# A change to a kernel

A Trainium2 kernel in raw Bass. Each change is traced through the code before it is run; then its result is given, and at the end why.

## The inputs

From the reference program:

~~~python
kernel_name = 'mk_cond_seq_d2_seqx_r2_79ede9'
~~~

The reference program's inputs, by name, type and shape:

~~~text
x: float32 [64, 128, 512]
cond_2048: float32 [64, 1024]
mask_BxSx1_fk1: float32 [64, 128, 1]
mask_BxS_ff1: float32 [64, 128]
L0_cond_ln_w: float32 [512]
L0_cond_ln_b: float32 [512]
L0_cond_Wq: float32 [512, 512]
L0_cond_bq: float32 [512]
L0_cond_Wk: float32 [512, 512]
L0_cond_bk: float32 [512]
L0_cond_Wv: float32 [512, 512]
L0_cond_bv: float32 [512]
L0_cond_W_emb: float32 [1024, 1024]
L0_cond_b_emb: float32 [1024]
L0_cond_ln2_w: float32 [512]
L0_cond_ln2_b: float32 [512]
L0_cond_W_out: float32 [512, 512]
L0_cond_b_out: float32 [512]
L1_cond_norm_w: float32 [512]
L1_cond_norm_b: float32 [512]
L1_cond_q_w: float32 [512, 512]
L1_cond_q_b: float32 [512]
L1_cond_k_w: float32 [512, 512]
L1_cond_k_b: float32 [512]
L1_cond_v_w: float32 [512, 512]
L1_cond_v_b: float32 [512]
L1_cond_emb_w: float32 [1024, 1024]
L1_cond_emb_b: float32 [1024]
L1_cond_sb_norm_w: float32 [512]
L1_cond_sb_norm_b: float32 [512]
L1_cond_out_w: float32 [512, 512]
L1_cond_out_b: float32 [512]
~~~

## The kernel

This version passes the check below. Parts that the changes do not touch are left out, as marked.

~~~python
from contextlib import ExitStack
from itertools import islice, zip_longest
import concourse.bass as bass
from concourse import mybir
F32 = mybir.dt.float32
F32R = mybir.dt.float32r
ALU = mybir.AluOpType
ACT = mybir.ActivationFunctionType
AX_X = mybir.AxisListType.X
P = 128
PAIR = 2
RING = 3
# ... lines 13 to 16 left out
def seq(per, pair, k):
    return pair * per + k
# ... lines 19 to 25 left out
def build(nc, T, out):
    x_d, cond_d = T["x"], T["cond_2048"]
    B, S, D = x_d.shape
    TE = cond_d.shape[1]
    NP = B // PAIR
    C = D // P
    H0, H1 = 8, 16
    HC = H1 // C
# ... lines 34 to 39 left out
    with root:
# ... lines 41 to 44 left out
        ps = [root.enter_context(nc.psum_tensor(f"bank{i}", [P, 512], F32)) for i in range(8)]
# ... lines 46 to 48 left out
        m.ident = sb("ident", [P, P])
# ... lines 50 to 87 left out
        m.rows = sb("rows", [P, D + RING * PAIR * P], F32R)
# ... lines 89 to 96 left out
        at = 0
# ... lines 98 to 112 left out
        s1 = {n: sem("l1_" + n) for n in (
            "stats", "var", "var_eps", "rstd", "xn", "xT_ps", "xT_hi", "xT_lo", "masks", "v_bias",
            "x_biased", "qk_ps", "k", "q", "masks_in", "v_ps", "v", "s_ps", "top", "prob", "pT_ps", "pT",
# ... lines 116 to 118 left out
        e = [{n: sem(f"l{l}_emb_{n}") for n in ("in0", "in1", "in2", "in3", "ps", "rows", "T_ps", "scale",
# ... lines 120 to 123 left out
        emb = [Embedding(nc, e[l], emb_w[l], m.cond_T, m.half_gain[:, l], m.half_shift[:, l], m.ident,
# ... lines 125 to 129 left out
        second = layer1(nc, m, s0, s1, ps, T, emb[1], x1_d, out, x_in[1], mask_d, vec_rows, vcol, B, NP, D, C, HC,
                        H1, D1)
        layer0(nc, root, m, s0, s1, ps, T, emb[0], opening, second, x_d, x1_d, x_in[0], mask_d, B, NP, D, C, H0, D0)
def first_steps(nc, m, s, ps, T, sem, emb, x_d, x_in, mask_d, vec_rows, vcol, B, D, C, KE):
    Q, K, V, O = range(4)
# ... lines 135 to 147 left out
    half = C * D
    raw = [t.rearrange("p (c d) -> p c d", c=C)
           for t in (m.heads[:, half:2 * half], m.heads[:, 0:half], m.gates[:], m.ends[:])]
    key_bias = m.rows[:, 0:D]
    mask_rows = m.rows[:, D:].rearrange("p (r f) -> p r f", r=RING)
# ... lines 153 to 180 left out
    def sync(sp):
        for dst, src in loads:
            sp.dma_start(dst, src).then_inc(small_in, 16)
# ... lines 184 to 190 left out
        for dst, src in loads2:
            sp.dma_start(dst, src).then_inc(small_in2, 16)
        sp.wait_ge(mask_step, 6)
        for n, part in enumerate((mask_hi, mask_lo)):
# ... lines 195 to 200 left out
    def gpsimd(pool):
        nc.gpsimd.memset(m.ident[:], 0.0).then_inc(made, 1)
        pool.wait_ge(made, ZEROED)
        nc.gpsimd.affine_select(out=m.ident[:], in_=m.ident[:], compare_op=ALU.not_equal, fill=1.0, base=0,
# ... lines 205 to 233 left out
    def scalar(act):
# ... lines 235 to 256 left out
        for pair in range(2):
            for n, rows in enumerate((mask_hi, mask_lo)):
                r = 64 + 32 * n
                act.dma_start(f32(mask_rows[r:r + 1, pair, :]).rearrange("o (b t) -> o b t", b=PAIR),
                              f32(rows[pair * PAIR:(pair + 1) * PAIR, 0, :])).then_inc(s["masks_in"], 16)
# ... lines 262 to 282 left out
    def vector(dve):
# ... lines 284 to 309 left out
        nc.vector.reduce_sum(m.chunk_of[:], m.ident[:].rearrange("p (a r) -> p r a", a=4), AX_X)\
# ... lines 311 to 347 left out
    def tensor(pe):
        def part(k):
            n = PARTS[k]
            pe.wait_ge(raw_in[n], 16)
            for c in range(C):
                last = nc.tensor.matmul(ps[PART_BANKS[k]][32 * c:32 * c + 32, :],
                                        vcol("L0_cond_ln_b", c).broadcast_to([P, 32]), raw[n][:, c, :], start=True,
                                        stop=True, tile_position=(0, 32 * c))
# ... lines 356 to 362 left out
        nc.tensor.transpose(ps[4][:, 0:2 * C], vec_in, m.ident[0:2 * C, 0:2 * C]).then_inc(vec_ps, 1)
        for n in range(2):
            last = nc.tensor.transpose(ps[5][:, n * B:(n + 1) * B], mask_in[:, n, :], m.ident[0:B, 0:B])
        last.then_inc(mask_ps, 1)
        pe.wait_ge(mask_step, 4)
        nc.tensor.transpose(ps[2][:, 0:B], mask_in[:, 1, :], m.ident[0:B, 0:B]).then_inc(mask_ps, 1)
        pe.wait_ge(vec_ready, 2)
        part(0)
        for b in range(PAIR):
            pe.wait_ge(s["xn"], b + 1)
            for c in range(C):
                last = nc.tensor.transpose(ps[X_BANKS[b]][:, c * P:(c + 1) * P], m.xn[:, b, c * P:(c + 1) * P],
                                           m.ident[:])
# ... lines 376 to 387 left out
        for k in range(KE):
            last = nc.tensor.transpose(ps[6][:, k * B:(k + 1) * B], cond_tanh[:, k * P:(k + 1) * P], m.ident[0:B, 0:B])
        last.then_inc(cond_ps, 1)
        pe.wait_ge(small_in2, 16 * len(loads2))
        rest = n_vec - 2 * C
        nc.tensor.transpose(ps[7][:, 0:rest], vec_in2, m.ident[0:rest, 0:rest]).then_inc(vec_ps, 1)
        pe.wait_ge(s["split_lo"], 2)
        yield
        pe.wait_ge(s["q_bias"], 1)
        total(2)
        yield
        pe.wait_ge(s["bias_v"], 1)
        pe.wait_ge(cond_ready, 1)
        pe.wait_ge(s["split_lo"], 3)
        yield
    return dict(sync=sync, gpsimd=gpsimd, scalar=scalar, vector=vector, tensor=tensor)
class Embedding:
    PARTS = 4
    def __init__(self, nc, s, w, cond_T, half_gain, half_shift, ident, columns, B, D, C, KE):
        self.nc, self.s, self.w, self.cond_T = nc, s, w, cond_T
        self.half_gain, self.half_shift, self.ident = half_gain, half_shift, ident
        self.bias, self.norm_gain, self.norm_shift = columns
        self.B, self.D, self.C, self.KE = B, D, C, KE
        self.wide = 2 * D // self.PARTS
    def room(self, parts, spare):
        B, C, D = self.B, self.C, self.D
        self.parts = [r.rearrange("p (k f) -> p k f", k=self.KE) for r in parts]
        self.rows = spare[:, 0:D]
        self.one_scale = spare[:, D:D + C * B].rearrange("p (c b) -> p c b", c=C)
        self.shift = spare[:, D + C * B:D + 2 * C * B].rearrange("p (c b) -> p c b", c=C)
    def load(self, sp, some):
        for q in some:
            sp.dma_start(self.parts[q], self.w[:, q * self.wide:(q + 1) * self.wide]
                         .rearrange("(k p) n -> p k n", p=P)).then_inc(self.s[f"in{q}"], 16)
    def products(self, pe, bank):
        for q in range(0, self.PARTS, 2):
            for t in range(2):
                pe.wait_ge(self.s[f"in{q + t}"], 16)
            at = q // 2 * self.wide
            for k in range(self.KE):
                for t in range(2):
                    last = self.nc.tensor.matmul(bank[self.B * t:self.B * t + self.B, at:at + self.wide],
                                                 self.cond_T[:, k, :], self.parts[q + t][:, k, :], start=(k == 0),
                                                 stop=(k == self.KE - 1), tile_position=(0, self.B * t))
        last.then_inc(self.s["ps"], 1)
    def copy_rows(self, dve, bank):
        dve.wait_ge(self.s["ps"], 1)
        self.nc.vector.tensor_copy(self.rows, bank[:, :]).then_inc(self.s["rows"], 1)
    def turned(self, pe, bank):
        pe.wait_ge(self.s["rows"], 1)
        for c in range(self.C):
            last = self.nc.tensor.transpose(bank[:, c * P:(c + 1) * P], self.rows[:, c * P:(c + 1) * P], self.ident[:])
        last.then_inc(self.s["T_ps"], 1)
    def leave_bank(self, dve, bank):
        nc, B, C = self.nc, self.B, self.C
        dve.wait_ge(self.s["T_ps"], 1)
        for c in range(C):
            at = (c % 2) * P + (c // 2) * B
            nc.vector.tensor_scalar(self.one_scale[:, c, :], bank[:, at:at + B], self.bias[c], 1.0, ALU.add, ALU.add)
            last = nc.vector.tensor_scalar(self.shift[:, c, :], bank[:, self.wide + at:self.wide + at + B],
                                           self.bias[C + c], None, ALU.add)
        last.then_inc(self.s["scale"], 1)
    def gains(self, dve):
        nc, C = self.nc, self.C
        dve.wait_ge(self.s["scale"], 1)
        for c in range(C):
            nc.vector.tensor_scalar(self.half_gain[:, c, :], self.one_scale[:, c, :], self.norm_gain[c], 0.5,
                                    ALU.mult, ALU.mult)
            last = nc.vector.scalar_tensor_tensor(self.shift[:, c, :], self.one_scale[:, c, :], self.norm_shift[c],
                                                  self.shift[:, c, :], ALU.mult, ALU.add)
        last.then_inc(self.s["scale"], 1)
        dve.wait_ge(self.s["scale"], 2)
        nc.vector.tensor_scalar(self.half_shift, self.shift, 0.5, None, ALU.mult).then_inc(self.s["done"], 1)
def project_rows(nc, w_hi, w_lo, m, a_hi, a_lo, b, bank, C):
    for c in range(C):
        yield nc.tensor.matmul(bank[:, :], a_hi[:, c, b, :], w_hi[:, m, c, :], start=(c == 0), stop=False)
        yield nc.tensor.matmul(bank[:, :], a_lo[:, c, b, :], w_hi[:, m, c, :], start=False, stop=False)
        yield nc.tensor.matmul(bank[:, :], a_hi[:, c, b, :], w_lo[:, m, c, :], start=False, stop=(c == C - 1))
def project_features(nc, w_hi, w_lo, m, f, a_hi, a_lo, dst, C, first, last=True):
    fs = slice(f * P, (f + 1) * P)
    for c in range(C):
# ... lines 469 to 474 stand in the diff
        pass
    return last
def several(n, steps):
    while list(islice(steps, n)):
        yield
def woven(one, other, n=None):
    for _ in islice(zip_longest(one, other), n):
        pass
def bodies(eng, NP, body, before=None):
    body(0, True, True, False)
    with eng.Fori(1, NP - 2) as i:
        body(i, False, True, False)
    for i in (NP - 2, NP - 1):
        if before:
            before(i)
        body(i, False, False, i == NP - 1)
def loop(eng, NP, body):
    with eng.Fori(1, NP - 2) as i:
        body(i, False, True, False)
    body(NP - 2, False, False, False)
    body(NP - 1, False, False, True)
def layer0(nc, ctx, m, s, s1, ps, T, emb, opening, second, x_d, x1_d, x_in, mask_d, B, NP, D, C, H, DH):
    Q, K, V, O = range(4)
    BQ, BV, BO = range(3)
    HB = 2
    DV = DH + 1
    DY = P + HB
    A_BANKS = (6, 2)
    w_hi, w_lo, ident, bias_all, mask_col, xr = m.w_hi, m.w_lo, m.ident, m.bias_all, m.mask_col, m.xr
    half_gain, half_shift, eps, neg_half, seen = m.half_gain, m.half_shift, m.eps, m.neg_half, m.seen
    xn, xT_hi, xT_lo, stats, mv, ve, rstd = m.xn, m.xT_hi, m.xT_lo, m.stats, m.mv, m.ve, m.rstd
    z, g, th, hs, h_hi, h_lo, x1, v_bias, mask_now = m.z, m.g, m.th, m.hs, m.h_hi, m.h_lo, m.x1, m.v_bias, m.mask_now
    def sb(name, shape):
        return ctx.enter_context(nc.sbuf_tensor(name, shape, F32))
    n = PAIR * D
    k_exp = m.heads[:, 0:n].rearrange("p (c b t) -> p c b t", c=C, b=PAIR)
    q_exp = m.heads[:, n:2 * n].rearrange("p (b d) -> p b d", b=PAIR)
    qT = m.heads[:, 2 * n:3 * n].rearrange("p (b c t) -> p b c t", b=PAIR, c=C)
    k_rows = m.heads[:, 3 * n:4 * n].rearrange("p (b c t) -> p b c t", b=PAIR, c=C)
    n = PAIR * H * DV
    v = m.pairs[:, 0:n].rearrange("p (b h d) -> p b h d", b=PAIR, h=H)
    att = m.pairs[:, n:n + PAIR * C * DY].rearrange("p (b c d) -> p b c d", b=PAIR, c=C)
    key_bias = m.rows[:, 0:D]
    mask_rows = m.rows[:, D:].rearrange("p (r f) -> p r f", r=RING)
    k_neg = sb("k_neg", [P, C, PAIR])
    q_max = sb("q_max", [P, PAIR, H])
    k_sum = sb("k_sum", [P, PAIR, C])
    q_sum = sb("q_sum", [P, PAIR, H])
    stats_y = sb("stats_y", [P, PAIR, 6])
    mv_y = sb("mv_y", [P, PAIR, 2])
    ve_y = sb("ve_y", [P, PAIR])
    rstd_y = sb("rstd_y", [P, PAIR])
    gains = sb("gains", [P, 2, C, PAIR])
    stored = s["stored"]
    LAST_O_BANKS = (5, 7)
    block = ctx.enter_context(nc.Block())
    @block.sync
    def _(sp):
        emit(opening["sync"](sp))
        following = second["sync"](sp)
        def load_masks(pair, slot):
            for n, r in enumerate((64, 96)):
                sp.dma_start(f32(mask_rows[r:r + 1, slot, :]),
                             mask_d[0, n, bass.ds(pair * PAIR, PAIR)].rearrange("b t -> (b t)").unsqueeze(0))\
                    .then_inc(s["masks_in"], 16)
        def store(prev):
            for b in range(PAIR):
                sp.wait_ge(s["x1"], seq(PAIR, prev, b + 1))
                sp.dma_start(x1_d[prev * PAIR + b], x1[:, b]).then_inc(stored, 16)
        def body(i, first, more, last):
            if not first:
                store(i - 1)
                sp.wait_ge(stored, seq(16 * PAIR, i - 1, 16 * PAIR))
            if more:
                sp.wait_ge(x_in, seq(16, i, 32))
                sp.wait_ge(s["masks_in"], seq(32, i, 64))
                load_rows(sp, x_d, xr, i + 2, (i + 2) % RING, x_in)
                load_masks(i + 2, (i + 2) % RING)
            else:
                next(following)
            if first:
                sp.wait_ge(emb.s["ps"], 1)
                for n, name in enumerate(("q_w", "k_w", "v_w", "out_w")):
# ... lines 558 to 628 left out
    def _(dve):
# ... lines 630 to 647 left out
        def x_low(pair, banks):
            for b in range(PAIR):
                dve.wait_ge(s["xT_hi"], seq(PAIR, pair, b + 1))
                nc.vector.tensor_tensor(xT_lo[:, :, b, :], banks[b][:, :].rearrange("p (c t) -> p c t", c=C),
# ... lines 652 to 693 left out
        def weights_of(i):
            for b in range(PAIR):
# ... lines 696 to 699 left out
                for r in range(2):
                    rows = slice(DH * r, DH * r + DH)
                    last = nc.vector.tensor_tensor(att[rows, b, :, DH * r:DH * r + DH], a[rows, :, 0:DH],
                                                   k_sum[rows, b, :].unsqueeze(2).broadcast_to([DH, C, DH]), ALU.mult)
                last.then_inc(s["att"], 1)
        def outputs(i):
            for b in range(PAIR):
                banks = ((4, 5), (6, 7))[b]
                dve.wait_ge(s["y_ps"], seq(PAIR, i, b + 1))
                for j in range(2):
                    a = ps[banks[j]][:, 0:2 * DY].rearrange("p (c d) -> p c d", c=2)
# ... lines 711 to 714 left out
                for j in range(2):
                    a = ps[banks[j]][:, 0:2 * DY].rearrange("p (c d) -> p c d", c=2)
# ... lines 717 to 783 left out
    def _(act):
        def x_high(pair, banks):
            for b in range(PAIR):
                act.wait_ge(s["xT_ps"], seq(PAIR, pair, b + 1))
                nc.scalar.activation(xT_hi[:, :, b, :], banks[b][:, :].rearrange("p (c t) -> p c t", c=C),
# ... lines 789 to 801 left out
        def gates(prev, some):
            act.wait_ge(s["gains"], seq(1, prev, 1))
            for b in some:
# ... lines 805 to 809 left out
        def tanhs(prev, some):
            for b in some:
# ... lines 812 to 853 left out
    def _(pe):
# ... lines 855 to 858 left out
        def x_transposed(pair):
            for b in range(PAIR):
                pe.wait_ge(s["xn"], seq(PAIR, pair, b + 1))
                for c in range(C):
                    last = nc.tensor.transpose(ps[2 + b][:, c * P:(c + 1) * P], xn[:, b, c * P:(c + 1) * P], ident[:])
                last.then_inc(s["xT_ps"], 1)
        def z_transposed(prev):
            for b in range(PAIR):
                pe.wait_ge(s["z"], seq(PAIR, prev, b + 1))
                for c in range(C):
                    last = nc.tensor.transpose(ps[6 + b][:, c * P:(c + 1) * P], z[:, b, c * P:(c + 1) * P], ident[:])
# ... lines 870 to 876 left out
        def weights_turned(i, b):
            pe.wait_ge(s["q_exp"], seq(PAIR, i, b + 1))
            pe.wait_ge(s["v"], seq(PAIR, i, PAIR))
            for c in range(C):
                done = nc.tensor.transpose(ps[(6, 4)[b]][:, c * P:(c + 1) * P], q_exp[:, b, c * P:(c + 1) * P],
                                           ident[:])
            done.then_inc(s["q_tr"], 1)
            for c in range(C):
                done = nc.tensor.transpose(ps[(7, 5)[b]][:, c * P:(c + 1) * P], k_exp[:, c, b, :], ident[:])
            done.then_inc(s["k_tr"], 1)
        def body(i, first, more, last):
            def keys(f):
                dst = ps[f // 2][:, (f % 2) * PAIR * P:(f % 2 + 1) * PAIR * P]
                run(project_features(nc, w_hi, w_lo, K, f, xT_hi, xT_lo, dst, C, True, False))
            def key_biases(f):
                dst = ps[f // 2][:, (f % 2) * PAIR * P:(f % 2 + 1) * PAIR * P]
                done = nc.tensor.matmul(dst, key_bias[:, f * P:(f + 1) * P], mask_rows[:, i % RING, :],
# ... lines 894 to 942 left out
            for b in range(PAIR):
# ... lines 944 to 949 left out
                for c in range(C):
                    for r in range(2):
                        rows = slice(DH * r, DH * r + DH)
                        done = nc.tensor.matmul(ps[A_BANKS[b]][rows, c * DV:(c + 1) * DV], k_rows[:, b, c, rows],
                                                v[:, b, 2 * c + r, :], start=True, stop=True,
                                                tile_position=(0, DH * r))
# ... lines 956 to 959 left out
            for b in range(PAIR):
                banks = ((4, 5), (6, 7))[b]
                pe.wait_ge(s["att"], seq(PAIR, i, b + 1))
                for c in range(C):
                    done = nc.tensor.matmul(ps[banks[c // 2]][:, (c % 2) * DY:(c % 2 + 1) * DY], qT[:, b, c, :],
# ... lines 965 to 978 left out
def layer1(nc, m, s0, s, ps, T, emb, x1_d, out, x_in, mask_d, vec_rows, vcol, B, NP, D, C, HC, H, DH):
    Q, K, V, O = range(4)
    BV, BO = 3, 4
    w_hi, w_lo, ident, bias_all, mask_col, xr = m.w_hi, m.w_lo, m.ident, m.bias_all, m.mask_col, m.xr
# ... lines 983 to 992 left out
    prob = m.heads[:, 0:H * P].rearrange("p (a c t) -> p a c t", a=HC, c=C)
    prob_T = m.heads[:, H * P:2 * H * P].rearrange("p (a c t) -> p a c t", a=HC, c=C)
# ... lines 995 to 1001 left out
    half = [m.v1[:, n * D:(n + 1) * D] for n in range(2)]
# ... lines 1003 to 1014 left out
    def sync(sp):
        def load_masks(pair):
            for a in range(HC):
# ... lines 1018 to 1023 left out
        def body(i, first, more, last):
# ... lines 1025 to 1032 left out
            if not last:
                sp.wait_ge(s["s_ps"], seq(PAIR * C, i, PAIR * C))
                sp.wait_ge(s["masks_in"], seq(16 * HC, i, 16 * HC))
# ... lines 1036 to 1121 left out
    def vector(dve):
# ... lines 1123 to 1136 left out
        def x_low(pair, b, banks=X_BANKS):
            dve.wait_ge(s["xT_hi"], seq(PAIR, pair, b + 1))
            nc.vector.tensor_tensor(xT_lo[:, :, b, :], ps[banks[b]][:, :].rearrange("p (c t) -> p c t", c=C),
                                    f32(xT_hi[:, :, b, :]), ALU.subtract).then_inc(s["xT_lo"], 1)
        def keys_out(pair, chunks):
            banks = qk_banks(pair, K)
            for c in chunks:
# ... lines 1144 to 1146 left out
                done = nc.vector.tensor_scalar(qk[:, K, c].rearrange("p b t -> p (b t)"),
                                               ps[banks[c // 2]][:, at:at + PAIR * P], qk_bias[:, K, c:c + 1],
# ... lines 1149 to 1151 left out
        def maxima(i, b, some):
            for a in some:
# ... lines 1154 to 1157 left out
        def end_outputs(prev, b):
            dve.wait_ge(s["prob"], seq(PAIR * C, prev, C * (b + 1)))
            nc.vector.reciprocal(p_sum[:, b, :].rearrange("p (c a) -> p c a", c=C),
                                 total[:, b, :].rearrange("p (a c) -> p c a", a=HC)).then_inc(s["p_sum"], 1)
# ... lines 1162 to 1190 left out
        def end_add(prev, slot, b, bank=O_BANK):
# ... lines 1192 to 1228 left out
        def first_step0():
            maxima(0, 0, range(HC))
# ... lines 1231 to 1234 left out
            maxima(i, 1, (0, 1, 2))
            end_outputs(i, 0)
            maxima(i, 1, (3,))
            if first:
                emb.leave_bank(dve, ps[Z_BANK])
            if not last:
                keys_out(i + 1, (0, 1))
            end_norm(i, 0)
            if first:
                emb.gains(dve)
            if not last:
                keys_out(i + 1, (2, 3))
            if more:
                row_stats(i + 2, slot_of(i + 2))
            end_silu(i, 0)
            if more:
                norm(i + 2, slot_of(i + 2))
            low_part(i, 0)
            if first:
                low(O)
        def body(i, first, more, last):
            step0(i, last)
            step1(i, False, more, last)
        bias_sums()
        yield
        row_stats(0, slot_of(0))
        yield
        norm(0, slot_of(0))
        yield
        for b in range(PAIR):
            x_low(0, b, (2, 3))
        yield
        row_stats(1, slot_of(1))
        yield
        keys_out(0, range(C))
        low(V)
        norm(1, slot_of(1))
        yield
        values(0, 0)
        yield
        values(0, 1)
        yield
        first_step0()
        step1(0, True, True, False)
        dve.wait_ge(s0["stored"], 16 * B)
        body(1, False, True, False)
        with dve.Fori(2, NP - 2) as i:
            body(i, False, True, False)
        body(NP - 2, False, False, False)
        body(NP - 1, False, False, True)
        end_outputs(NP - 1, 1)
        end_norm(NP - 1, 1)
        end_add(NP - 1, slot_of(NP - 1), 0)
        end_silu(NP - 1, 1)
        low_part(NP - 1, 1)
        end_add(NP - 1, slot_of(NP - 1), 1, LAST_O_BANK)
    def scalar(act):
        def x_high(pair, b, banks=X_BANKS):
            act.wait_ge(s["xT_ps"], seq(PAIR, pair, b + 1))
            nc.scalar.activation(xT_hi[:, :, b, :], ps[banks[b]][:, :].rearrange("p (c t) -> p c t", c=C),
                                 ACT.Copy).then_inc(s["xT_hi"], 1)
        def queries_out(pair, chunks):
            banks = qk_banks(pair, Q)
            for c in chunks:
                if c % 2 == 0:
                    act.wait_ge(s["qk_ps"], seq(C, pair, 2 + c // 2 + 1))
                at = (c % 2) * PAIR * P
                done = nc.scalar.activation(qk[:, Q, c].rearrange("p b t -> p (b t)"),
                                            ps[banks[c // 2]][:, at:at + PAIR * P], ACT.Identity,
                                            bias=qk_bias[:, Q, c:c + 1])
                if c % 2:
                    done.then_inc(s["q"], 1)
        def exps(i, b, first):
            for a in range(HC):
                act.wait_ge(s["top"], seq(PAIR * C, i, b * C + a + 1))
                for c in range(C):
                    h = C * a + c
                    last = nc.scalar.activation(prob[:, a, c, :], ps[a][:, c * P:(c + 1) * P], ACT.Exp,
                                                bias=top[:, b, h:h + 1], accum_out=total[:, b, h:h + 1])
                last.then_inc(s["prob"], 1)
        def prob_out(i, b, some):
            for a in some:
                act.wait_ge(s["pT_ps"], seq(PAIR * C, i, b * C + a + 1))
                nc.scalar.activation(prob_T[:, a], ps[a][:, :].rearrange("p (c t) -> p c t", c=C),
                                     ACT.Copy).then_inc(s["pT"], 1)
        def copy_yT(prev, b):
            act.wait_ge(s["yT_ps"], seq(PAIR, prev, b + 1))
            nc.scalar.activation(yT[:], ps[Y_BANK][:, :].rearrange("p (c t) -> p c t", c=C),
                                 ACT.Copy).then_inc(s["yT"], 1)
        def gate(prev, b, bank=Z_BANK):
            if b == 0:
                act.wait_ge(s["gains"], seq(1, prev, 1))
            act.wait_ge(s["z_ps"], seq(PAIR, prev, b + 1))
            for c in range(C):
                last = nc.scalar.activation(g[:, b, c, :], ps[bank][:, c * P:(c + 1) * P], ACT.Identity,
                                            scale=gains[:, 0, c, b:b + 1], bias=gains[:, 1, c, b:b + 1])
            last.then_inc(s["g"], 1)
        def tanh(prev, b):
            act.wait_ge(s["g"], seq(PAIR, prev, b + 1))
            nc.scalar.activation(th[:, b], g[:, b], ACT.Tanh).then_inc(s["tanh"], 1)
        def h_high(prev, b):
            act.wait_ge(s["silu"], seq(PAIR, prev, b + 1))
            nc.scalar.activation(h_hi[:, :, b, :], hs[:, b], ACT.Copy).then_inc(s["h_hi"], 1)
        def high(n):
            act.wait_ge(s[f"raw{n}"], 16)
            if n in (K, Q, O):
                last = nc.scalar.activation(w_hi[:, n], m.raw[n], ACT.Copy)
            else:
                for c in range(C):
                    last = nc.scalar.activation(w_hi[:, n, c, :], m.raw[n][:, c, :], ACT.Copy, scale=weight_gain(c))
            last.then_inc(s["hi"], 1)
        for k in range(2):
            act.wait_ge(s["part_ps"], k + 1)
            nc.scalar.activation(half[k], ps[2 + k][:, :], ACT.Copy).then_inc(s["part"], 1)
        for n in (K, Q):
            act.wait_ge(s[f"raw{n}"], 16)
            for c in range(C):
                last = nc.scalar.activation(m.raw[n][:, c, :], m.raw[n][:, c, :], ACT.Copy, scale=weight_gain(c))
            last.then_inc(s["scaled"], 1)
        yield
        act.wait_ge(s["scaled"], 2)
        act.wait_ge(s0["kT_ps"], 2 * NP)
        high(K)
        yield
        act.wait_ge(s0["q_ps"], PAIR * NP)
        high(Q)
        yield
        for b in range(PAIR):
            x_high(0, b, (2, 3))
        yield
        act.wait_ge(s0["v_ps"], PAIR * NP)
        high(V)
        queries_out(0, (0, 1))
        yield
        queries_out(0, (2, 3))
        def step0(i, first, last):
            if not first:
                copy_yT(i - 1, 1)
            exps(i, 0, first)
            if not first:
                gate(i - 1, 1)
                tanh(i - 1, 1)
            prob_out(i, 0, (0,))
            if not first:
                h_high(i - 1, 1)
            prob_out(i, 0, (1, 2, 3))
            if not last:
                x_high(i + 1, 0)
                x_high(i + 1, 1)
        def step1(i, first, last):
            copy_yT(i, 0)
            exps(i, 1, first)
            gate(i, 0)
            tanh(i, 0)
            if not last:
                queries_out(i + 1, (0, 1))
            prob_out(i, 1, (0,))
            h_high(i, 0)
            prob_out(i, 1, (1, 2, 3))
            if not last:
                queries_out(i + 1, (2, 3))
        def body(i, first, more, last):
            step0(i, False, last)
            step1(i, False, last)
        step0(0, True, False)
        act.wait_ge(s0["o_ps"], PAIR * NP)
        high(O)
        step1(0, True, False)
        loop(act, NP, body)
        copy_yT(NP - 1, 1)
        gate(NP - 1, 1, LAST_Z_BANK)
        tanh(NP - 1, 1)
        h_high(NP - 1, 1)
    def tensor(pe):
        def x_transposed(pair, b, banks=X_BANKS):
            pe.wait_ge(s["xn"], seq(PAIR, pair, b + 1))
            for c in range(C):
                last = nc.tensor.transpose(ps[banks[b]][:, c * P:(c + 1) * P], xn[:, b, c * P:(c + 1) * P], ident[:])
            last.then_inc(s["xT_ps"], 1)
        def z_transposed(prev, b, bank=Z_BANK):
            pe.wait_ge(s["z"], seq(PAIR, prev, b + 1))
            for c in range(C):
                last = nc.tensor.transpose(ps[bank][:, c * P:(c + 1) * P], z[:, b, c * P:(c + 1) * P], ident[:])
            last.then_inc(s["z_ps"], 1)
        def out_rows(prev, b, bank=O_BANK):
            pe.wait_ge(s["h_lo"], seq(PAIR, prev, b + 1))
            done = None
            for done in project_rows(nc, w_hi, w_lo, O, h_hi, h_lo, b, ps[bank], C):
                yield
            done.then_inc(s["o_ps"], 1)
        def projected(pair, n, chunks):
            banks = qk_banks(pair, n)
            for f in chunks:
                dst = ps[banks[f // 2]][:, (f % 2) * PAIR * P:(f % 2 + 1) * PAIR * P]
                done = None
                for done in project_features(nc, w_hi, w_lo, n, f, xT_hi, xT_lo, dst, C, True):
                    yield
                if f % 2:
                    done.then_inc(s["qk_ps"], 1)
        def value_rows(i, b):
            done = None
            for done in project_rows(nc, w_hi, w_lo, V, xT_hi, xT_lo, b, ps[v_banks(i)[b]], C):
                yield
            done.then_inc(s["v_ps"], 1)
        def scores(i, b):
            if b == 0:
                pe.wait_ge(s["masks_in"], seq(16 * HC, i, 16 * HC))
                pe.wait_ge(s["q"], seq(2, i, 2))
                pe.wait_ge(s["k"], seq(2, i, 2))
            for a in range(HC):
                rows = slice(DH * a, DH * a + 2)
                nc.tensor.matmul(ps[a][:, :], one_rows[rows, :],
                                 mask_rows[rows, b * P:(b + 1) * P].unsqueeze(1).broadcast_to([2, C, P]),
                                 start=True, stop=False, tile_position=(DH * a, 0))
            for c in range(C):
                for a in range(HC):
                    rows = slice(DH * a, DH * a + DH)
                    last = nc.tensor.matmul(ps[a][:, c * P:(c + 1) * P], qk[rows, Q, c, b, :], qk[rows, K, c, b, :],
                                            start=False, stop=(c == C - 1), tile_position=(DH * a, 0))
                    if c == C - 1:
# ... lines 1455 to 1464 stand in the diff
                pe.wait_ge(s["y"], seq(PAIR, i, 1))
            elif not first:
                pe.wait_ge(s["y"], seq(PAIR, i - 1, PAIR))
            pe.wait_ge(s["pT"], seq(PAIR * C, i, C * (b + 1)))
            for c in range(C):
                for a in range(HC):
                    last = nc.tensor.matmul(ps[Y_BANK][DH * a:DH * a + DH, c * P:(c + 1) * P],
                                            v[:, b, HC * c + a, :], prob_T[:, a, c, :], start=True, stop=True,
                                            tile_position=(0, DH * a))
            last.then_inc(s["yT_ps"], 1)
        def turned(prev, b):
            pe.wait_ge(s["yT"], seq(PAIR, prev, b + 1))
            for c in range(C):
                last = nc.tensor.transpose(ps[Y_BANK][:, c * P:(c + 1) * P], yT[:, c, :], ident[:])
                if c == C - 1:
                    last.then_inc(s["y_ps"], 1)
                yield
        def norm_bias(c, wide):
            return vcol("L1_cond_norm_b", c).broadcast_to([P, wide])
        for k, n in enumerate((Q, K)):
            pe.wait_ge(s[f"raw{n}"], 16)
            for c in range(C):
                last = nc.tensor.matmul(ps[2 + k][32 * c:32 * c + 32, :], norm_bias(c, 32), m.raw[n][:, c, :],
                                        start=True, stop=True, tile_position=(0, 32 * c))
            last.then_inc(s["part_ps"], 1)
        yield
        pe.wait_ge(s["part"], 2)
        yield
        for k, n in enumerate((Q, K)):
            for f in range(C):
                nc.tensor.matmul(ps[3][:, n * C + f:n * C + f + 1], half[k][:, f * P:(f + 1) * P], chunk_of[:, 0:1],
                                 start=True, stop=True)
        pe.wait_ge(s[f"raw{V}"], 16)
        for c in range(C):
            last = nc.tensor.matmul(ps[2][:, :], norm_bias(c, P), m.raw[V][:, c, :], start=(c == 0), stop=(c == C - 1))
        last.then_inc(s["sum_ps"], 1)
        yield
        pe.wait_ge(s["bias"], 1)
        yield
        for b in range(PAIR):
            x_transposed(0, b, (2, 3))
        yield
        pe.wait_ge(s["xT_lo"], PAIR)
        pe.wait_ge(s["bias"], 1)
        pe.wait_ge(s["lo_qk"], 1)
        run(projected(0, K, range(C)))
        pe.wait_ge(s["lo_qk"], 2)
        run(projected(0, Q, (0, 1)))
        yield
        run(projected(0, Q, (2, 3)))
        pe.wait_ge(s["lo_vo"], 1)
        run(value_rows(0, 0))
        yield
        run(value_rows(0, 1))
        yield
        def step0(i, last):
            scores(i, 0)
# ... lines 1522 to 1531 stand in the diff
                pe.wait_ge(s["g"], seq(PAIR, i - 1, PAIR))
                x_transposed(i + 1, 1)
            pe.wait_ge(s["v"], seq(PAIR, i, PAIR))
            run(out_rows(i - 1, 1))
            mixed(i, 0, False)
        def first_step0():
            scores(0, 0)
            pe.wait_ge(s0["x1"], PAIR * NP)
            x_transposed(1, 0)
# ... lines 1541 to 1554 stand in the diff
                    emb.turned(pe, ps[Z_BANK])
                woven(projected(i + 1, K, (0, 1)), turned(i, 0))
                if not first:
                    pe.wait_ge(s["out"], seq(PAIR, i - 1, PAIR))
                run(projected(i + 1, K, (2, 3)))
                if first:
                    pe.wait_ge(emb.s["scale"], 1)
# ... lines 1562 to 1568 stand in the diff
        def body(i, first, more, last):
            step0(i, last)
            step1(i, False, last)
        first_step0()
        step1(0, True, False)
        pe.wait_ge(s["lo_vo"], 2)
        loop(pe, NP, body)
        woven(out_rows(NP - 1, 0), turned(NP - 1, 1))
        z_transposed(NP - 1, 1, LAST_Z_BANK)
        run(out_rows(NP - 1, 1, LAST_O_BANK))
    return dict(sync=sync, gpsimd=gpsimd, scalar=scalar, vector=vector, tensor=tensor)
_INS = ["x", "cond_2048", "mask_BxSx1_fk1", "mask_BxS_ff1", "L0_cond_ln_w", "L0_cond_ln_b", "L0_cond_Wq",
        "L0_cond_bq", "L0_cond_Wk", "L0_cond_bk", "L0_cond_Wv", "L0_cond_bv", "L0_cond_W_emb", "L0_cond_b_emb",
        "L0_cond_ln2_w", "L0_cond_ln2_b", "L0_cond_W_out", "L0_cond_b_out", "L1_cond_norm_w", "L1_cond_norm_b",
        "L1_cond_q_w", "L1_cond_q_b", "L1_cond_k_w", "L1_cond_k_b", "L1_cond_v_w", "L1_cond_v_b",
        "L1_cond_emb_w", "L1_cond_emb_b", "L1_cond_sb_norm_w", "L1_cond_sb_norm_b", "L1_cond_out_w",
        "L1_cond_out_b"]
def kernel(**inputs):
    import numpy as _np
    import concourse.bacc as _bacc
    from concourse import mybir as _mybir
    from concourse.bass_utils import run_bass_kernel_spmd as _run
    nc = _bacc.Bacc("TRN2", target_bir_lowering=False, num_devices=1)
    arrays, tensors = {}, {}
    for name in _INS:
        a = _np.ascontiguousarray(inputs[name])
        arrays[f"in_{name}"] = a
        tensors[name] = nc.dram_tensor(f"in_{name}", a.shape, _mybir.dt.from_np(a.dtype), kind="ExternalInput").ap()
    out = nc.dram_tensor("out", inputs["x"].shape, _mybir.dt.float32, kind="ExternalOutput").ap()
    build(nc, tensors, out)
    r = _run(nc, [arrays], core_ids=[0])
    return r.results[0]["out"]
~~~

## The check

Each version is built for the chip and then run in the instruction-level simulator with its race detector on. The run must end, and the outputs must be finite and agree with the reference within bounds. A version can fail by a data race, a semaphore race, a deadlock, NaN or inf, wrong values, a read of memory that it has not written, or a refusal by the build. The simulator fills memory that was never written with NaN and refuses most reads of bytes that still belong to an earlier tile. The race detector takes semaphore waits and drains, with what follows from them, as order. Queue order serves between TensorE's matmuls and transposes, except in the row-tile case below; on another engine it does not order a compute instruction's write after an earlier compute instruction's read, whatever the distance. It also counts as data races, when nothing orders them, two engines on one PSUM bank and 32-partition quadrant, reads included; two matmuls from different row tiles of one tiling mode into one bank and quadrant; and two Pool instructions in which different Q7 cores both read or both write the same 16 partitions, the cores being counted from each operand's start partition. A wait on an engine's compute instruction covers its earlier compute instructions. Most reads of SBUF or PSUM bytes last written under another tensor's name are refused, padding included.

## Change 1, to the kernel above

~~~diff
--- before.py
+++ after.py
@@ -469,6 +469,15 @@
         yield nc.tensor.matmul(dst, w_hi[:, m, c, fs], a_hi[:, c], start=(first and c == 0), stop=False)
         yield nc.tensor.matmul(dst, w_hi[:, m, c, fs], a_lo[:, c], start=False, stop=False)
         yield nc.tensor.matmul(dst, w_lo[:, m, c, fs], a_hi[:, c], start=False, stop=(last and c == C - 1))
+def turn_halves(nc, ident, blocks):
+    half = P // 2
+    for pair in blocks:
+        for r in range(2):
+            for n, (dst, src) in enumerate(pair):
+                rows = slice(half * (r ^ n), half * (r ^ n) + half)
+                last = nc.tensor.transpose(dst[:, rows], src[rows, :], ident[rows, rows],
+                                           tile_position=(half * (r ^ n), 0))
+    return last
 def run(steps):
     last = None
     for last in steps:
@@ -1455,10 +1464,9 @@
                         last.then_inc(s["s_ps"], 1)
         def prob_turned(i, b, some):
             for a in some:
-                pe.wait_ge(s["prob"], seq(PAIR * C, i, b * C + a + 1))
-                for c in range(C):
-                    last = nc.tensor.transpose(ps[a][:, c * P:(c + 1) * P], prob[:, a, c, :], ident[:])
-                last.then_inc(s["pT_ps"], 1)
+                pe.wait_ge(s["prob"], seq(PAIR * C, i, b * C + a + 2))
+                turn_halves(nc, ident, [[(ps[a + n][:, c * P:(c + 1) * P], prob[:, a + n, c, :]) for n in range(2)]
+                                        for c in range(C)]).then_inc(s["pT_ps"], 2)
         def mixed(i, b, first):
             pe.wait_ge(s["v"], seq(PAIR, i, b + 1))
             if b == 1:
@@ -1522,10 +1530,10 @@
             woven(out_rows(i - 1, 0), turned(i - 1, 1))
             run(value_rows(i, 0))
             z_transposed(i - 1, 1)
-            prob_turned(i, 0, (0, 1))
+            prob_turned(i, 0, (0,))
             pe.wait_ge(s["out"], seq(PAIR, i - 1, 1))
             run(value_rows(i, 1))
-            prob_turned(i, 0, (2, 3))
+            prob_turned(i, 0, (2,))
             if not last:
                 pe.wait_ge(s["v"], seq(PAIR, i, 1))
                 x_transposed(i + 1, 0)
@@ -1541,14 +1549,14 @@
             x_transposed(1, 1)
             pe.wait_ge(s["v"], PAIR)
             emb.products(pe, ps[O_BANK])
-            prob_turned(0, 0, range(HC))
+            prob_turned(0, 0, (0, 2))
             mixed(0, 0, True)
         def step1(i, first, last):
             scores(i, 1)
             if last:
                 run(turned(i, 0))
                 z_transposed(i, 0)
-                prob_turned(i, 1, range(HC))
+                prob_turned(i, 1, (0, 2))
             else:
                 pe.wait_ge(s["xT_lo"], seq(PAIR, i + 1, PAIR))
                 if first:
@@ -1562,7 +1570,7 @@
                 z_transposed(i, 0)
                 pe.wait_ge(s["k"], seq(2, i + 1, 1))
                 run(projected(i + 1, Q, (0, 1)))
-                prob_turned(i, 1, range(HC))
+                prob_turned(i, 1, (0, 2))
                 pe.wait_ge(s["k"], seq(2, i + 1, 2))
                 run(projected(i + 1, Q, (2, 3)))
             mixed(i, 1, first)
~~~

### Trace

1. The diff, hunk by hunk.
- Hunk 1 adds `turn_halves`. It issues fp32 transposes of 64-partition halves, with `tile_position=(half * (r ^ n), 0)`, into two destinations per block.
- Hunk 2 changes `prob_turned`. It waits on `s["prob"]` for a+2 instead of a+1, calls `turn_halves` over banks `ps[a]` and `ps[a + 1]`, and adds 2 to `s["pT_ps"]` once.
- Hunk 3 changes layer 1 `step0`: `(0, 1)` becomes `(0,)` and `(2, 3)` becomes `(2,)`.
- Hunk 4 changes `first_step0`: `range(HC)` becomes `(0, 2)`.
- Hunks 4 and 5 make the same change in both arms of `step1`.

2. Shapes and values. C = 4 (the mask matmul fills a 512-column bank with `[2, C, P]`), and HC = 16 / 4 = 4. For r=0, n=0, `rows` is 0:64. `src[rows, :]` is [64, 128], `ident[rows, rows]` is [64, 64] and `dst[:, rows]` is [128, 64]. The product `src[rows].T @ I` gives dst[t, s] = src[s, t] for s in 0..63. For r=1, n=0, `rows` is 64:128, whose diagonal block of `ident` is again an identity. Both halves of both destinations are covered, since r ^ n takes 0 and 1 for each n. When both land, the 128 by 128 result equals the old transpose.

3. Operand legality. The operands start at partitions 0 or 64, and the row tile position equals that start. The output starts at partition 0, matching column 0. Each output is 64 fp32 columns inside one 2 KiB bank. `prob`, `ident` and PSUM are used in the same engine roles as before. Every byte read was already read by the removed transpose, with `prob[:, a + 1]` covered by the larger wait. No unwritten read appears.

4. Is the wait reachable? `exps` increments `s["prob"]` once per a. With i=0, b=0, a=0 the wait is for 2, and with a=2 it is for 4. With b=1 the targets are 6 and 8. For i=1 they are 10, 12, 14 and 16. ACT issues all four `exps` before any `prob_out`, and they depend on `s["top"]`, which follows from `s["s_ps"]` of the preceding `scores`. In a middle trip, `prob_turned(i, 0, (0,))` needs the a=1 exp, which the old pair `(0, 1)` also needed. In the last trip, `(0, 2)` asks for the same final count as `range(HC)`. No cycle is added.

5. Do the consumers' counts still match? `prob_out` waits for `b * C + a + 1`. The increments take `pT_ps` to 2, then 4, then 6, then 8 for i=0. A wait for 1 is met by the first increment to 2, after both banks were issued; a wait for 3 is met at 4. Per pair the total stays 8, equal to `PAIR * C`. All increments come from PE in one sequence, so no second producer can meet a wait. The skill's overview speaks of compute increments of 1, while here it is 2. No printed line shows the builder refusing that, so it remains a small build risk.

6. Bank use against the other engines. Before `turn_halves` writes `ps[a]` and `ps[a+1]`, the wait on `prob` for a+2 covers ACT's Exp reads of both banks. Those reads themselves came after `top`, which DVE raised from the maxima. ACT's copy of banks 0 and 1 can run while PE writes banks 2 and 3, which are different banks. That side closes on `pe.wait_ge(s["prob"], seq(PAIR * C, i, b * C + a + 2))`.

7. Does PE collide with itself? The calls for a=0, c=0 expand as follows.
- r=0, n=0: row tile 0, bank 0, columns 0:64.
- r=0, n=1: row tile 64, bank 1, columns 64:128.
- r=1, n=0: row tile 64, bank 0, columns 64:128.
- r=1, n=1: row tile 0, bank 1, columns 0:64.

All four use 64-row tiles with 128 output columns, so there is one tiling mode. Each output covers partitions 0..127, hence all four quadrants. The first and third write bank 0 from row tiles 0 and 64. The second and fourth write bank 1 from row tiles 64 and 0.

8. Does anything order the first against the third? Inside `turn_halves` there is no wait and no increment until the returned `last`. The only instruction between them writes bank 1 from row tile 64. It shares a row tile with the third, but it is neither a wait nor a drain, so it does not order the first against the third. The alternation over `n` puts adjacent instructions in different banks; it creates no completion dependency. The PSUM page of the Trainium skill says different row tiles must not access one bank at once, and that two TensorE writes from different row tiles of one mode into one bank and quadrant raise a collision. The check excepts row tiles from TensorE queue order and counts this pair.

9. Do disjoint columns save it? Columns 0:64 and 64:128 share no byte, but the rule is by bank and quadrant. The next block repeats it: c=1, r=0, n=0 writes bank 0 from row tile 0 after c=0, r=1, n=0 wrote it from row tile 64. Calls with a=2 do the same in banks 2 and 3. The in-order completion of matmuls stated on the TensorE page does not remove this, since the PSUM page reports the collision for row tiles despite it.

10. Contrast with nearby code. In `scores`, row tile `DH * a` writes only `ps[a]`, so each row tile keeps its own bank. In `mixed`, tiles are `(0, DH * a)`, which are column tiles on different partitions. Neither shares a bank across row tiles of one mode, so neither supports the new pattern.

11. Weighing. Counts, values and waits hold. The fault found is the pair of unordered transposes from row tiles 0 and 64 into bank 0, reached in `first_step0` on every schedule and repeated for every pair. The smaller risk is the increment of 2. The forecast is a data race reported as a PSUM bank conflict between two TensorE instructions.

Verdict before the run: it fails with a data race (chance of passing: 11 in 100).

### Result

The version failed with a data race.

~~~text
PsumBankConflict: PSUM bank conflict (core 0): PE WRITE(bank0) and the earlier PE WRITE(bank0) both use PSUM bank 0, partitions 0-31, and nothing orders them: the earlier instruction is PE instruction #6033 and engine PE is only synchronized with PE instructions through #5990. PSUM collision: two Tensor Engine matmuls from different row tiles (stationary operands at SBUF partitions 0 and 64, tiling mode 64x128) write the same PSUM bank quadrant (partitions 0-127 and 0-127) without ordering. The PE array runs different row tiles of one tiling mode concurrently; on trn2 this is NRT error 1004 (PSUM_COLLISION) at 4 or more fp32 columns per matmul and silently wrong sums at 1-2 columns.
Prior Instruction I-3553 :  PE Matmult wait:S[l1_prob]>=2 out=[dt.float32@bank0_set:[[512, 128], [1, 64]]] in=[dt.float32@ident_set:[[128, 64], [1, 64]], dt.float32@heads_set:[[4096, 64], [1, 128]]] start_tensor_calc=True stop_tensor_calc=True is_transpose=True tile_size=(64, 128) tile_position=(0, 0) 
Current Instruction I-3555 :  PE Matmult out=[dt.float32@bank0_set+64:[[512, 128], [1, 64]]] in=[dt.float32@ident_set+8256:[[128, 64], [1, 64]], dt.float32@heads_set+262144:[[4096, 64], [1, 128]]] start_tensor_calc=True stop_tensor_calc=True is_transpose=True tile_size=(64, 128) tile_position=(64, 0) 
~~~

## Trying a fix

Steps 7 to 9 found this fault. I-3553 is the `r=0, n=0` call from row tile 0 and I-3555 the `r=1, n=0` call from row tile 64; both write bank 0 in mode 64x128. Splitting source columns gives column tiles instead.

~~~diff
--- before.py
+++ after.py
@@ -476,6 +476,6 @@
             for n, (dst, src) in enumerate(pair):
                 rows = slice(half * (r ^ n), half * (r ^ n) + half)
-                last = nc.tensor.transpose(dst[:, rows], src[rows, :], ident[rows, rows],
-                                           tile_position=(half * (r ^ n), 0))
+                last = nc.tensor.transpose(dst[rows, :], src[:, rows], ident[:],
+                                           tile_position=(0, half * (r ^ n)))
     return last
 def run(steps):
~~~

Every half now contracts all 128 partitions from row tile 0 and writes 64 output partitions, so the two halves of a bank use different quadrants and queue order holds. The paired banks, the `prob` waits and the increment of 2 stay. Both halves still cover each block. The remaining risk is the builder's handling of a transpose at column tile 64; `mixed` already places matmuls by column tile, so that weighs little. Chance of passing: 90 in 100.

The patched version was refused by the build.

~~~text
DOES NOT COMPILE: (Matmult: I-3554)Source Kernel "kernel:"File "kernel.py",line 478 [INTERNAL_ERROR] [NCC_IBIR151] PSUM partition on transpose matrix multiplication outputs must be 0, got partition 64 instead!
[cut]
~~~

### A second try, on top of the first

The first try's cause stands untested, since the run did not reach the simulator; its patch fell short at the build. NCC_IBIR151 names Matmult I-3554 and line 478: a transpose output must start at PSUM partition 0, but got 64. The patched call with `r=0, n=1` has `half * (r ^ n)` equal to 64, so `dst[rows, :]` starts at partition 64. The message is cut. The rule named is for transposes. A plain matmul with `ident` as the moving operand gives the same block: `src[:, rows].T @ ident` is source columns `rows`, turned. Layer 0 already issues such matmuls from `m.heads`, with `k_rows[:, b, c, rows]` into `ps[A_BANKS[b]][rows, ...]` at `tile_position=(0, DH * r)`, DH being 512 / 8 = 64. Only the instruction's kind has to change.

~~~diff
--- before.py
+++ after.py
@@ -476,6 +476,6 @@
             for n, (dst, src) in enumerate(pair):
                 rows = slice(half * (r ^ n), half * (r ^ n) + half)
-                last = nc.tensor.transpose(dst[rows, :], src[:, rows], ident[:],
-                                           tile_position=(0, half * (r ^ n)))
+                last = nc.tensor.matmul(dst[rows, :], src[:, rows], ident[:], start=True, stop=True,
+                                        tile_position=(0, half * (r ^ n)))
     return last
 def run(steps):
~~~

The build's transpose rule no longer applies, and layer 0 shows this operand shape and column tile in the same tensor. All writes come from row tile 0, so the bank conflict between row tiles 0 and 64 stays closed. Each matmul opens and closes its own group, so a cleared written-bit loses no sum. The product with `ident` adds only zeros to each value. A later count fault hidden by the conflict is the main, small risk. Chance of passing: 91 in 100.

The patched version passed the check.

The pass confirms that writing both halves of a bank from row tile 0, on separate partition halves, removes the collision; the program changed, so this is a cure. It does not prove the product with `ident` on a chip, where the patched version was not run. The pairing, the larger wait and the increment of 2 stay; the row-tile split and transpose mode are given up. The value 64 for DH rests partly on the left-out line that sets `D0`. Every caller goes through `turn_halves`.

## Why change 1 failed

The deciding rule is in the PSUM page of the Trainium skill and in the check: different row tiles of one tiling mode may not write one bank and quadrant unordered. The kernel before the change turned `prob[:, a, c, :]` with `ident[:]`, all 128 rows at once, so queue order served between the transposes.

The first patch met a second rule, at the build: a float32 transpose must write from PSUM partition 0, while a plain float32 matmul may start its output at a column tile. The first try took `mixed` as support, but `mixed` issues plain matmuls, so it shows nothing about a transpose at column tile 64.

A chip could be harmed by the failing pattern, if the two writes overlap in time: each transpose writes 64 fp32 columns, and the PSUM page measured error 1004 at 4 or more. This kernel was not run on one.

The trace in hindsight. Steps 7 and 8 decided it, by listing row tile and bank for each of the four calls; step 9 rightly rejects disjoint columns. Recounted: waits 2, 4, 6, 8, then 10 to 16, and a `pT_ps` total of 8 per pair, all hold.

Steps 4 and 6 lean on left-out lines of `maxima` for how `s["top"]` is raised. The doubt in step 5 about an increment of 2 is settled for the build and the simulator: the patched version keeps `.then_inc(s["pT_ps"], 2)`.

To carry over. Where TensorE instructions run from different row tiles, list row tile, bank and quadrant for every instruction, and require an order that follows from waits or drains, or a separate bank or quadrant, wherever two row tiles of one mode would write the same bank and quadrant, even at disjoint columns or with another bank's write between them. If the split moves to column tiles instead, check that the instruction may write at that partition: a float32 transpose must start its output at PSUM partition 0.
